# A change to a kernel

A Trainium2 kernel in raw Bass. Each change is traced through the code before it is run; then its result is given, and at the end why.

## The inputs

From the reference program:

~~~python
kernel_name = 'mk_prb_d2_jaxref_r8_b3da35'
~~~

The reference program's inputs, by name, type and shape:

~~~text
L0_attn_x: float32 [32, 256, 128]
L0_attn_latent_w: float32 [128, 36]
L0_attn_latent_b: float32 [36]
L0_attn_Wd_w: float32 [16, 128, 36]
L0_attn_Wd_b: float32 [16, 36]
L0_attn_out_w: float32 [576, 128]
L0_attn_out_b: float32 [128]
L0_ffn_Wr: float32 [128, 8]
L0_ffn_br: float32 [8]
L0_ffn_W1: float32 [8, 128, 512]
L0_ffn_b1: float32 [8, 512]
L0_ffn_W2: float32 [8, 512, 128]
L0_ffn_b2: float32 [8, 128]
L1_attn_wq: float32 [128, 128]
L1_attn_wk: float32 [128, 128]
L1_attn_wv: float32 [128, 128]
L1_attn_wgq: float32 [128, 64]
L1_attn_wgk: float32 [128, 64]
L1_attn_wgv: float32 [128, 64]
L1_attn_r_out_w: float32 [64, 128]
L1_attn_gate_local_w: float32 [16, 8]
L1_attn_gate_remote_w: float32 [16, 8]
L1_attn_w_out: float32 [128, 128]
L1_ffn_gate_w: float32 [128, 64]
L1_ffn_shared_gate_w: float32 [128, 1]
L1_ffn_shared_gate_up_w: float32 [128, 512]
L1_ffn_shared_down_w: float32 [256, 128]
L1_ffn_expert_gate_up_w: float32 [64, 128, 128]
L1_ffn_expert_down_w: float32 [64, 64, 128]
~~~

## The kernel

This version passes the check below. Parts that the changes do not touch are left out, as marked.

~~~python
from contextlib import ExitStack
import concourse.bass as bass
from concourse import mybir
F32 = mybir.dt.float32
BF16 = mybir.dt.bfloat16
U32 = mybir.dt.uint32
I32 = mybir.dt.int32
ALU = mybir.AluOpType
ACT = mybir.ActivationFunctionType
AX = mybir.AxisListType
P = 128
NEG = -1e30
EPS = 1e-5
class Batch:
    def __init__(self, pair, half):
        self.pair, self.half, self.b = pair, half, pair * 2 + half
    def next(self):
        return Batch(self.pair, 1) if self.half == 0 else Batch(self.pair + 1, 0)
def program(nc, a, out):
    x = a["L0_attn_x"]
    B, T, C = x.shape
    H, _, L = a["L0_attn_Wd_w"].shape
    E0 = a["L0_ffn_Wr"].shape[1]
    NT = B * T // P
    TILES = NT + E0
    E1 = a["L1_ffn_gate_w"].shape[1]
    IS = a["L1_ffn_shared_down_w"].shape[0]
    DL = a["L1_attn_wgq"].shape[1]
    W = 32
    NL = 64
    CHUNK = T // NL
    PAIRS = H // 2
    SCALE0 = float((C // H) ** -0.5)
    LP = 64
    XCH = 4
    TRIPLES = -(-H // 3)
    DEN = 96
    THIRD = DEN - 2 * L
    ROWS = 3 * L + 3
    LR = L + E0
    PARTS = ((0, 0, 0, L), (1, 0, L, L), (2, 0, 2 * L, THIRD), (2, THIRD, DEN + 3, L - THIRD))
    ctx = ExitStack()
    with ctx:
# ... lines 44 to 46 left out
        def sb(name, shape, dt=F32):
            return scope[0].enter_context(nc.sbuf_tensor(name, shape, dt))
        def sem(name):
            return ctx.enter_context(nc.semaphore(name))
        bank = [ctx.enter_context(nc.psum_tensor(f"bank{i}", [P, 512], F32)) for i in range(4)]
        bankA, bankB = bank[0], bank[1]
        bankY = bank[2:4]
        bankS = ctx.enter_context(nc.psum_tensor("bankS", [P, 2, 512], F32))
        bankT = ctx.enter_context(nc.psum_tensor("bankT", [P, 2, 512], F32))
# ... lines 56 to 68 left out
        NB = T // W
# ... lines 70 to 112 left out
        KF = F0 // P
        TILES = NT + E0
        WC = 2 * F0 + KF
# ... lines 116 to 140 left out
        xs_d = nc.dram_tensor("xs_sorted", [TILES * P, C], F32).ap()
        ys_d = nc.dram_tensor("ys_sorted", [TILES * P, C], F32).ap()
# ... lines 143 to 186 left out
        scope[0] = ctx
        CAP = 64
        IE = a["L1_ffn_expert_down_w"].shape[1]
        GE = 8
        NG = E1 // GE
        RW = C + E1
        slot_i = sb("slot_i", [CAP, 1], I32)
        slot_f = sb("slot_f", [CAP, 2])
        full_tiles = sb("full_tiles", [E1, CAP, NT])
        tile_row = sb("tile_row", [E1, 2, CAP])
        tile_at = sb("tile_at", [CAP, E1])
        row_at = sb("row_at", [CAP, E1], I32)
        ridx = sb("ridx", [CAP, 2, GE], I32)
        cg = sb("cg", [CAP, 2, GE, P])
        below = sb("below", [CAP, GE, P])
        tok = sb("tok", [CAP, 2, GE])
        dump = sb("dump", [CAP, GE])
        sidx = sb("sidx", [CAP, 2, GE], I32)
        xg = sb("xg", [CAP, 2, GE, RW])
        xgT = sb("xgT", [P, 2, GE * CAP])
        wge = sb("wge", [P, 2, GE, 2 * IE])
        wde = sb("wde", [IE, 2, GE, C])
        the = sb("the", [IE, GE * CAP])
        ae = sb("ae", [IE, GE * CAP])
        wblk = sb("wblk", [CAP, 2, GE * GE])
        yo = sb("yo", [CAP, 2, GE, C])
        cnt_d = nc.dram_tensor("counts", [E1 * NT, P], F32).ap()
        PAD = P
        xtab_d = nc.dram_tensor("xtab", [B * T + PAD, C + E1], F32).ap()
        acc_d = nc.dram_tensor("acc", [B * T + PAD, C], F32).ap()
        names = """consts zeroed zeroed1 w_in x_in0 x_in1 bn stats_done var rstd_done xn_done xn_kept xnT_ps xnT_sb kv_ps kv_sb
        q_ps q_sb s_ps red_done mT_ps mT_sb st_ps exp_done av_done rz_done y_sb zt_ps zt_sb out_ps xa_done cst dumped passed xs_zero rt ex0 rk_ps staged scat0 scat1 te_done xs_in0 xs_in1 w1_sb xsT_ps xsT_sb h_ps h_act h_dve
        yt_ps yt_sb ys_out0 ys_out1 yg_t x1_all te_go w1_in pads
        yg0 yg1 gidx x1_done bn1 stats1 var1 rstd1 xn1_done tT_ps tT_sb xp_done qk_ps rt_ps rt_sb qx_done kt_sb g_ps g_sb gk_sb
        rstep M_done ex_in ex_done tab_done cnt_ps cnt_sb v_ps v_sb s2_ps red2 sub_done exp2 tr_done shg_ps shu_ps tanh_sh
        sh1_done sh_sb shd_ps av_ps rd_done remn_done rem2_ps gate_ps gate_sb comb aT_done ao_ps r1_done res_done
        tab_out0 tab_out1 res_out0 res_out1 l1_consts wprep xpr_sb slots cnt_out f4 cg_in0 cg_in1 sel sidx_done xg_in0 xg_in1 xgT_ps xgT_sb gu_ps
        the_sb ae1 ae_sb oe_ps wblk_sb yo_sb rix added we_in0 we_in1 tr4 m_in0 m_in1 rz_ps rzb_sb""".split()
        S = {n: sem(n) for n in names}
        x_in = [S["x_in0"], S["x_in1"]]
        block = ctx.enter_context(nc.Block())
        def passed(eng):
            eng.sem_inc(S["passed"], 1)
        NW = 15 + 4 + 2 * KF + 1
        hbank = [bankS, bankT]
        xv = x.rearrange("b (t p) c -> p (b t) c", p=P)
        LOOP = B // 2 - 1
        MAX_BEFORE = ((), (), (0,), (1,), (3,), (4,), (6,), (7,), ())
        MAX_AFTER = ((), (), (), (2,), (), (5,), (), (), ())
        DENS = ((), (), (0,), (1,), (), (2,), (3,), (), (4, 5))
        SPREAD = ((), (), (), (0,), (1,), (), (2,), (3,), (4, 5))
        @block.sync
        def _(sp):
            sp.dma_start(xa_all[:, 0:4, :], xv[:, 0:4, :]).then_inc(x_in[0], 16)
            sp.wait_ge(S["zeroed"], 5)
            for e in range(2):
# ... lines 243 to 278 left out
            sp.dma_start(sdw[:, :, :], a["L1_ffn_shared_down_w"].rearrange("(k p) c -> p k c", p=P)).then_inc(S["w1_in"], 16)
            sp.dma_start(acc_d[B * T:B * T + PAD, :], zeros[:, :]).then_inc(S["pads"], 16)
            sp.dma_start(xtab_d[B * T:B * T + PAD, 0:C], zeros[:, :]).then_inc(S["pads"], 16)
            sp.dma_start(xtab_d[B * T:B * T + PAD, C:C + E1], zeros[:, 0:E1]).then_inc(S["pads"], 16)
            def maxima(n):
                sp.wait_ge(S["mT_sb"], n.b + 1)
                for e in range(2):
                    r = LP * e + L
                    sp.dma_start(qT[r:r + 1, n.half], mT[PAIRS * e:PAIRS * (e + 1), n.half, :]).then_inc(S[f"m_in{n.half}"], 16)
# ... lines 288 to 290 left out
            def load(i, u):
                if u is not None:
                    sp.dma_start(xsb[:, u], xs_d[bass.ds((i * 2 + u) * P, P), :]).then_inc(S[f"xs_in{u}"], 16)
            def store(i, u):
                sp.wait_ge(S["yt_sb"], i * 2 + (u + 1))
                sp.dma_start(ys_d[bass.ds((i * 2 + u) * P, P), :], ysb[:, u]).then_inc(S[f"ys_out{u}"], 16)
            sp.wait_ge(S["scat0"], 16 * (NT // 2))
            sp.wait_ge(S["scat1"], 16 * (NT // 2))
# ... lines 299 to 309 left out
            def save_table(n):
                sp.wait_ge(S["tab_done"], n.b + 1)
                sp.dma_start(xtab_d[bass.ds(n.b * T, T), :].rearrange("(t p) c -> p t c", p=P), tab[:, n.half]).then_inc(S[f"tab_out{n.half}"], 16)
            def save_stream(b):
                sp.wait_ge(S["res_done"], b.b + 2)
                sp.dma_start(acc_d[bass.ds(b.b * T, T), :].rearrange("(t p) c -> p t c", p=P), res[:, b.half]).then_inc(S[f"res_out{b.half}"], 16)
            save_table(Batch(0, 0))
            with sp.Fori(0, LOOP) as i:
# ... lines 318 to 326 left out
            sp.wait_ge(S["cnt_sb"], B + 1)
            sp.dma_start(cnt_d.rearrange("(e n) p -> e (n p)", e=E1), cnt_all[:, :]).then_inc(S["cnt_out"], 16)
            def weights(g):
                u = g.half
                sp.dma_start(wge[:, u], a["L1_ffn_expert_gate_up_w"][bass.ds(g.b * GE, GE)].rearrange("e h f -> h e f")).then_inc(S[f"we_in{u}"], 16)
                sp.dma_start(wde[:, u], a["L1_ffn_expert_down_w"][bass.ds(g.b * GE, GE)].rearrange("e i h -> i e h")).then_inc(S[f"we_in{u}"], 16)
            weights(Batch(0, 0))
            weights(Batch(0, 1))
            with sp.Fori(0, NG // 2 - 1) as i:
                for g in (Batch(i, 0), Batch(i, 1)):
                    sp.wait_ge(S["oe_ps"], g.b + 1)
                    weights(g.next().next())
            sp.wait_ge(S["added"], 16 * E1)
            sp.dma_start(out.rearrange("b t c -> (b t) c"), acc_d[0:B * T, :]).then_inc(S["dumped"], 16)
            sp.wait_ge(S["dumped"], 16)
        @block.gpsimd
        def _(pool):
# ... lines 344 to 383 left out
            def chain(ins):
                nonlocal made
                made += 1
                ins.then_inc(S["cst"], 1)
                pool.wait_ge(S["cst"], made)
            def keep(v, op, fill, base, pattern, step):
                chain(pool.affine_select(out=v, in_=v, compare_op=op, fill=fill, base=base, pattern=pattern, channel_multiplier=step))
# ... lines 391 to 410 left out
            def stage_a(n):
                pool.wait_ge(S["stats_done"], n.b + 1)
                passed(pool)
                pool.tensor_scalar(rstd[:, 0], mv[:, :, 1], EPS, None, ALU.add).then_inc(S["var"], 1)
                pool.wait_ge(S["var"], n.b + 1)
                pool.tensor_tensor(rstd[:, 1], rstd[:, 0], halfneg[:, :], ALU.pow).then_inc(S["rstd_done"], 1)
                pool.wait_ge(S["xn_done"], n.b + 1)
                pool.tensor_copy(xn_all[:, bass.ds(n.b * 2, 2), :], xn[:, n.half]).then_inc(S["xn_kept"], 1)
            stage_a(Batch(0, 0))
            with pool.Fori(0, LOOP) as i:
# ... lines 421 to 425 left out
            def scatter(i, u, first):
                n = i * 2 + u
                if not first:
                    pool.wait_ge(S[f"scat{u}"], i * 16)
                pool.tensor_copy(stage_x[:, u, :], xn_all[:, bass.ds(n, 1), :].rearrange("p a c -> p (a c)"))
                pool.tensor_copy(stage_p[:, u, :], pos_all[:, bass.ds(n, 1)]).then_inc(S["staged"], 1)
                pool.wait_ge(S["staged"], n + 1)
                passed(pool)
                pool.indirect_dma_start(out=xs_d, out_offset=bass.IndirectOffsetOnAxis(ap=stage_p[:, u, :], axis=0),
                                        in_=stage_x[:, u, :], in_offset=None).then_inc(S[f"scat{u}"], 16)
            for u in range(2):
                scatter(0, u, True)
            with pool.Fori(1, NT // 2) as i:
                for u in range(2):
                    scatter(i, u, False)
            pool.wait_ge(S["ys_out0"], 16 * (TILES // 2))
            pool.wait_ge(S["ys_out1"], 16 * (TILES // 2))
# ... lines 443 to 447 left out
            def gather(m):
                u = m.half
                pool.tensor_copy(idx_g[:, u, :], pos_all[:, bass.ds(m.b * 2, 2)])
                pool.tensor_copy(gate_g[:, u, :], gate_all[:, bass.ds(m.b * 2, 2)]).then_inc(S["gidx"], 1)
                pool.wait_ge(S["gidx"], m.b + 1)
                passed(pool)
                for t in range(2):
                    pool.indirect_dma_start(out=yg[:, u, t, :], out_offset=None, in_=ys_d,
                                            in_offset=bass.IndirectOffsetOnAxis(ap=idx_g[:, u, t:t + 1], axis=0)).then_inc(S[f"yg{u}"], 16)
            def deviation(n):
                pool.wait_ge(S["stats1"], n.b + 1)
                passed(pool)
                pool.tensor_scalar(rstd[:, 0], mv[:, :, 1], EPS, None, ALU.add).then_inc(S["var1"], 1)
                pool.wait_ge(S["var1"], n.b + 1)
                pool.tensor_tensor(rstd[:, 1], rstd[:, 0], halfneg[:, :], ALU.pow).then_inc(S["rstd1"], 1)
            gather(Batch(0, 0))
            gather(Batch(0, 1))
            deviation(Batch(0, 0))
            with pool.Fori(0, LOOP) as i:
                for b in (Batch(i, 0), Batch(i, 1)):
                    deviation(b.next())
                    gather(b.next().next())
            deviation(Batch(LOOP, 1))
            pool.iota(slot_i[:, :], pattern=[[0, 1]], base=0, channel_multiplier=1).then_inc(S["slots"], 1)
            for u in range(2):
                pool.wait_ge(S[f"res_out{u}"], 16 * (B // 2) + 16)
                pool.wait_ge(S[f"tab_out{u}"], 16 * (B // 2) + 16)
            pool.wait_ge(S["cnt_out"], 16)
            pool.wait_ge(S["f4"], 1)
            def count_rows(g):
                u = g.half
                pool.tensor_copy(ridx[:, u, :], row_at[:, bass.ds(g.b * GE, GE)]).then_inc(S["rix"], 1)
                pool.wait_ge(S["rix"], g.b + 1)
                passed(pool)
                for e in range(GE):
                    pool.indirect_dma_start(out=cg[:, u, e, :], out_offset=None, in_=cnt_d,
                                            in_offset=bass.IndirectOffsetOnAxis(ap=ridx[:, u, e:e + 1], axis=0)).then_inc(S[f"cg_in{u}"], 16)
            def token_rows(g):
                u = g.half
                pool.wait_ge(S["sidx_done"], g.b + 1)
                passed(pool)
                for e in range(GE):
                    pool.indirect_dma_start(out=xg[:, u, e, :], out_offset=None, in_=xtab_d,
                                            in_offset=bass.IndirectOffsetOnAxis(ap=sidx[:, u, e:e + 1], axis=0)).then_inc(S[f"xg_in{u}"], 16)
            def add_rows(g):
                u = g.half
                pool.wait_ge(S["yo_sb"], g.b + 1)
                passed(pool)
                for e in range(GE):
                    pool.indirect_dma_start(out=acc_d, out_offset=bass.IndirectOffsetOnAxis(ap=sidx[:, u, e:e + 1], axis=0),
                                            in_=yo[:, u, e, :], in_offset=None, compute_op=ALU.add).then_inc(S["added"], 16)
                    pool.wait_ge(S["added"], (g.b * GE + (e + 1)) * 16)
                    passed(pool)
            def step4(g, n):
                if n:
                    count_rows(n)
                    token_rows(n)
                if g:
                    add_rows(g)
            step4(None, Batch(0, 0))
            with pool.Fori(0, NG // 2 - 1) as i:
                step4(Batch(i, 0), Batch(i, 1))
                step4(Batch(i, 1), Batch(i + 1, 0))
            step4(Batch(NG // 2 - 1, 0), Batch(NG // 2 - 1, 1))
            step4(Batch(NG // 2 - 1, 1), None)
        @block.vector
        def _(dve):
            def stats0(n, chunks):
                if chunks:
                    dve.wait_ge(x_in[1], 16 * chunks)
                else:
                    dve.wait_ge(x_in[0], 16)
                passed(dve)
                for t in range(2):
                    ins = dve.bn_stats(stats[:, t, :], xa_all[:, bass.ds(n.b * 2 + t, 1), :].rearrange("p a c -> p (a c)"))
                ins.then_inc(S["bn"], 1)
                dve.wait_ge(S["bn"], n.b + 1)
                passed(dve)
                for t in range(2):
                    ins = dve.bn_aggr(mv[:, t, :], stats[:, t, :])
                ins.then_inc(S["stats_done"], 1)
            def norm(n, prior):
                u = n.half
                if prior:
                    dve.wait_ge(S["xn_kept"], n.b - 1)
                    dve.wait_ge(S["xnT_ps"], n.b - 1)
                dve.wait_ge(S["rstd_done"], n.b + 1)
                dve.wait_ge(S["stats_done"], n.b + 1)
                for t in range(2):
                    ins = dve.tensor_scalar(xn[:, u, t, :], xa_all[:, bass.ds(n.b * 2 + t, 1), :].rearrange("p a c -> p (a c)"),
                                            mv[:, t, 0:1], rstd[:, 1, t:t + 1], ALU.subtract, ALU.mult)
                ins.then_inc(S["xn_done"], 1)
            def kv(n):
                u = n.half
                dve.wait_ge(S["kv_ps"], n.b + 1)
                for e in range(2):
                    r = slice(LP * e, LP * (e + 1))
                    dve.tensor_scalar(kT[r, u, e, :], bankB[r, 0:T], lb[r, 0:1], None, ALU.add)
                values = bankB[:, 256:256 + 2 * LR].rearrange("p (t l) -> p t l", t=2)
                for j, l0, r0, w in PARTS:
                    dve.tensor_copy(vaug[:, u, :, j, r0:r0 + w], values[:, :, l0:l0 + w])
                dve.tensor_copy(lg_all[:, bass.ds(n.b * 2, 2), :],
                                values[:, :, L:LR]).then_inc(S["kv_sb"], 1)
            def red(n, g):
                dve.wait_ge(S["s_ps"], n.b * PAIRS + (g + 1))
                dve.tensor_reduce(mneg[:, n.half, 0, :, g], bankS[:, :, 0:128], AX.X, ALU.max, negate=True)
                dve.tensor_reduce(mneg[:, n.half, 1, :, g], bankS[:, :, 128:384], AX.X, ALU.max,
                                  negate=True).then_inc(S["red_done"], 1)
            def denominators(b, k):
                dens = slice(DEN, DEN + min(3, H - 3 * k))
                dve.wait_ge(S["av_done"], b.b * H + min(3 * k + 3, H))
                dve.reciprocal(rz[dens, k % 2, :], bankY[k % 2][dens, 0:T]).then_inc(S["rz_done"], 1)
            def normalise(b, k):
                dve.wait_ge(S["rz_ps"], b.b * TRIPLES + (k + 1))
                dve.tensor_copy(rzb[0:ROWS, k % 2, :], bankY[k % 2][0:ROWS, T:2 * T]).then_inc(S["rzb_sb"], 1)
                dve.wait_ge(S["rzb_sb"], b.b * TRIPLES + (k + 1))
                dve.tensor_tensor(zT[0:ROWS, b.half, k, :], bankY[k % 2][0:ROWS, 0:T], rzb[0:ROWS, k % 2, :], ALU.mult).then_inc(S["y_sb"], 1)
            def resid(b):
                dve.wait_ge(S["out_ps"], b.b + 1)
                dve.tensor_tensor(xa_all[:, bass.ds(b.b * 2, 2), :], bankB[:, 0:2 * C].rearrange("p (t c) -> p t c", t=2),
                                  xa_all[:, bass.ds(b.b * 2, 2), :], ALU.add).then_inc(S["xa_done"], 1)
            def step(b, n, m):
                for g in range(1, PAIRS + 1):
# ... lines 571 to 604 left out
            def link(ins):
                nonlocal done
                done += 1
                ins.then_inc(S["rt"], 1)
                dve.wait_ge(S["rt"], done)
            def cast(v, shape):
                return v.to_broadcast(shape)
# ... lines 612 to 647 left out
            def expert_tile(i, u, first):
                j = i * 2 + u
                e = dve.value_load(te_i[0:1, bass.ds(j, 1)], min_val=0, max_val=E0 - 1)
                if not first:
                    dve.wait_ge(S["h_dve"], j - 1)
                dve.tensor_copy(w1b[:, u, :], wall[:, bass.ds(e, 1), 0:F0 + KF].rearrange("p a c -> p (a c)")).then_inc(S["w1_sb"], 1)
                dve.wait_ge(S["w1_sb"], j + 1)
                dve.wait_ge(S["h_ps"], j + 1)
# ... lines 656 to 682 left out
            dve.tensor_scalar(sdw[:, :, :], sdw[:, :, :], 0.5, None, ALU.mult).then_inc(S["wprep"], 1)
            def norm1(n, prior):
                u = n.half
                dve.wait_ge(S[f"yg{u}"], n.pair * 32 + 32)
# ... lines 687 to 700 left out
            def norm1_end(n):
                u = n.half
                dve.wait_ge(S["rstd1"], n.b + 1)
                dve.wait_ge(S["stats1"], n.b + 1)
                dve.wait_ge(S[f"tab_out{u}"], n.pair * 16 + 16)
                for t in range(2):
                    ins = dve.tensor_scalar(tab[:, u, t, 0:C], xa_all[:, bass.ds(n.b * 2 + t, 1), :].rearrange("p a c -> p (a c)"),
                                            mv[:, t, 0:1], rstd[:, 1, t:t + 1], ALU.subtract, ALU.mult)
                ins.then_inc(S["xn1_done"], 1)
            def pool_latents(n):
                dve.wait_ge(S["tT_sb"], n.b * 2 + 1)
                dve.tensor_reduce(xp[:, n.half, :], xT1[:, n.half, :].rearrange("p (n k) -> p n k", k=CHUNK), AX.X,
                                  ALU.add).then_inc(S["xp_done"], 1)
            def spread(dst, src):
                return dve.tensor_tensor(dst, src.rearrange("p (n q) -> p n q", q=W).unsqueeze(2).to_broadcast([P, NB, 4, W]),
                                         headcol[:, :].unsqueeze(1).unsqueeze(3).to_broadcast([P, NB, 4, W]), ALU.mult)
            def queries(n):
                dve.wait_ge(S["qk_ps"], n.b + 1)
                spread(qx[:, n.half], bank[1][:, 0:T]).then_inc(S["qx_done"], 1)
            RSTEPS = 4
# ... lines 721 to 749 left out
            def latents(n):
                u = n.half
                dve.wait_ge(S["g_ps"], n.b + 1)
                spread(gqx[:, u], bank[2][:, 0:T])
                dve.tensor_tensor(gvx[:, u], bank[2][:, 320:320 + 2 * DL].rearrange("p (k c) -> p k c", k=2),
                                  quadcol[:, 0:DL].unsqueeze(1).to_broadcast([P, 2, DL]), ALU.mult).then_inc(S["g_sb"], 1)
            def count(n):
                u = n.half
                dve.wait_ge(S["cnt_sb"], n.b + 1)
                dve.wait_ge(S["cnt_ps"], n.b + 1)
                dve.tensor_scalar(carry[:, u, :], bank[3][0:E1, T - 1:T], carry[:, 1 - u, :], None, ALU.add)
                dve.tensor_scalar(cnt_all[:, bass.ds(n.b * T, T)], bank[3][0:E1, 0:T], carry[:, 1 - u, :], None, ALU.add).then_inc(S["cnt_sb"], 1)
            def values(n):
                for k in range(2):
                    dve.wait_ge(S["v_ps"], n.b * 2 + (k + 1))
                    dve.tensor_tensor(vx[:, n.half, 4 * k:4 * k + 4, :], bank[k][:, :].rearrange("p (n c) -> p n c", c=C),
                                      quadcol[:, :].unsqueeze(1).to_broadcast([P, 4, C]), ALU.mult).then_inc(S["v_sb"], 1)
            def shift(b, g):
                k = g % 2
                s = (bankS, bankT)[k][:, :, 0:6 * NL].rearrange("p b (g k) -> p b g k", k=NL)
                dve.wait_ge(S["s2_ps"], b.b * 4 + (g + 1))
                dve.tensor_reduce(mxs[:, k, :].rearrange("p (b g) -> p b g", b=2), s, AX.X, ALU.max).then_inc(S["red2"], 1)
                dve.wait_ge(S["red2"], b.b * 4 + (g + 1))
                if g >= 2:
                    dve.wait_ge(S["tr_done"], b.b * 4 + (g - 1))
                dve.tensor_tensor(pr[:, k, :].rearrange("p (b g k) -> p b g k", b=2, k=NL), s,
                                  mxs[:, k, :].rearrange("p (b g) -> p b g", b=2).unsqueeze(3).to_broadcast([P, 2, 6, NL]),
                                  ALU.subtract).then_inc(S["sub_done"], 1)
            def turn(b, g):
                dve.wait_ge(S["exp2"], b.b * 4 + (g + 1))
                dve.transpose(pt[:, 2 * g:2 * g + 2].rearrange("p b g k q -> p (b g k q)"), pr[:, g % 2, :]).then_inc(S["tr_done"], 1)
            def shared(b):
                dve.wait_ge(S["tanh_sh"], b.b + 1)
                h = shT[:, :, :].rearrange("p k t -> p (k t)")
                dve.scalar_tensor_tensor(h, tsh[:, :], 1.0, bank[0][:, :], ALU.add, ALU.mult).then_inc(S["sh1_done"], 1)
                dve.wait_ge(S["sh1_done"], b.b + 1)
                dve.wait_ge(S["shu_ps"], b.b + 1)
                dve.tensor_tensor(h, h, bank[1][:, :], ALU.mult).then_inc(S["sh_sb"], 1)
            def finish_remote(b):
                dve.wait_ge(S["av_ps"], b.b + 1)
                dve.reciprocal(rdr[:, :], bank[3][0:DL, T:2 * T]).then_inc(S["rd_done"], 1)
                dve.wait_ge(S["rd_done"], b.b + 1)
                dve.tensor_tensor(remn[:, :], bank[3][0:DL, 0:T], rdr[:, :], ALU.mult).then_inc(S["remn_done"], 1)
                dve.reciprocal(rdl[:, :], bank[2][:, T:2 * T])
# ... lines 794 to 813 left out
            def step1(b, n, m):
# ... lines 815 to 843 left out
                if b:
                    finish(b)
            norm1(Batch(0, 0), False)
            norm1_end(Batch(0, 0))
            step1(None, Batch(0, 0), Batch(0, 1))
            with dve.Fori(0, LOOP) as i:
                step1(Batch(i, 0), Batch(i, 1), Batch(i + 1, 0))
                step1(Batch(i, 1), Batch(i + 1, 0), Batch(i + 1, 1))
# ... lines 852 to 854 left out
            def link4(ins):
                nonlocal steps4
                steps4 += 1
                ins.then_inc(S["sel"], 1)
                dve.wait_ge(S["sel"], steps4)
            for u in range(2):
                dve.wait_ge(S[f"res_out{u}"], 16 * (B // 2) + 16)
                dve.wait_ge(S[f"tab_out{u}"], 16 * (B // 2) + 16)
            dve.wait_ge(S["cnt_sb"], B + 1)
            dve.wait_ge(S["slots"], 1)
            dve.tensor_copy(slot_f[:, 0:1], slot_i[:, :])
            link4(dve.tensor_scalar(slot_f[:, 1:2], slot_i[:, :], float(NT), None, ALU.mult))
            link4(dve.tensor_tensor(full_tiles[:, :, :],
                                    cnt_all[:, :].rearrange("e (n p) -> e n p", p=P)[:, :, P - 1].unsqueeze(1).to_broadcast([E1, CAP, NT]),
                                    iota_f[0:E1, 0:CAP].unsqueeze(2).to_broadcast([E1, CAP, NT]), ALU.is_le))
            link4(dve.tensor_reduce(tile_row[:, 0, :], full_tiles[:, :, :], AX.X, ALU.add))
            link4(dve.tensor_scalar(tile_row[:, 0, :], tile_row[:, 0, :], float(NT - 1), None, ALU.min))
            dve.tensor_scalar(tile_row[:, 1, :], tile_row[:, 0, :], slot_f[:, 1:2], None, ALU.add).then_inc(S["tr4"], 1)
            dve.wait_ge(S["tr4"], 2)
            dve.tensor_scalar(tile_at[:, :], bank[0][0:CAP, 0:E1], float(P), None, ALU.mult)
            dve.tensor_copy(row_at[:, :], bank[0][0:CAP, E1:2 * E1]).then_inc(S["f4"], 1)
            dve.wait_ge(S["f4"], 1)
            def slots(g):
                u = g.half
                at = steps4
                dve.wait_ge(S[f"cg_in{u}"], g.pair * (16 * GE) + 16 * GE)
                dve.tensor_scalar(below[:, :, :], cg[:, u], slot_f[:, 0:1], None, ALU.is_le).then_inc(S["sel"], 1)
                dve.wait_ge(S["sel"], g.b * 4 + (at + 1))
                dve.tensor_reduce(tok[:, 0, :], below[:, :, :], AX.X, ALU.add).then_inc(S["sel"], 1)
                dve.wait_ge(S["sel"], g.b * 4 + (at + 2))
                dve.tensor_tensor(tok[:, 1, :], tok[:, 0, :], tile_at[:, bass.ds(g.b * GE, GE)], ALU.add).then_inc(S["sel"], 1)
                dve.wait_ge(S["sel"], g.b * 4 + (at + 3))
                dve.tensor_scalar(dump[:, :], tok[:, 1, :], float(B * T), slot_f[:, 0:1], ALU.is_ge, ALU.mult).then_inc(S["sel"], 1)
                dve.wait_ge(S["sel"], g.b * 4 + (at + 4))
                dve.tensor_tensor(sidx[:, u, :], tok[:, 1, :], dump[:, :], ALU.add).then_inc(S["sidx_done"], 1)
            def experts(g):
                u = g.half
                dve.wait_ge(S[f"xg_in{u}"], g.pair * (16 * GE) + 16 * GE)
                dve.tensor_copy(wblk[:, u, :].rearrange("p (e k) -> p e k", k=GE), xg[:, u, :, bass.ds(g.b * GE + C, GE)]).then_inc(S["wblk_sb"], 1)
                dve.wait_ge(S["the_sb"], g.b + 1)
                dve.scalar_tensor_tensor(ae[:, :], the[:, :], 1.0, bank[2][0:IE, :], ALU.add, ALU.mult).then_inc(S["ae1"], 1)
                dve.wait_ge(S["ae1"], g.b + 1)
                dve.tensor_tensor(ae[:, :], ae[:, :], bank[3][0:IE, :], ALU.mult).then_inc(S["ae_sb"], 1)
                dve.wait_ge(S["oe_ps"], g.b + 1)
                dve.wait_ge(S["wblk_sb"], g.b + 1)
                for k in range(2):
                    diag = wblk[:, u, 4 * k * (GE + 1):4 * k * (GE + 1) + 3 * (GE + 1) + 1:GE + 1]
                    ins = dve.scalar_tensor_tensor(yo[:, u, 4 * k:4 * k + 4, :], bankS[0:CAP, k, :].rearrange("p (e c) -> p e c", c=C), 0.5,
                                                   diag.unsqueeze(2).to_broadcast([CAP, 4, C]), ALU.mult, ALU.mult)
                ins.then_inc(S["yo_sb"], 1)
            def step4(g, n):
                if n:
                    slots(n)
                if g:
                    experts(g)
            step4(None, Batch(0, 0))
            with dve.Fori(0, NG // 2 - 1) as i:
                step4(Batch(i, 0), Batch(i, 1))
                step4(Batch(i, 1), Batch(i + 1, 0))
            step4(Batch(NG // 2 - 1, 0), Batch(NG // 2 - 1, 1))
            step4(Batch(NG // 2 - 1, 1), None)
        @block.scalar
        def _(act):
            def xnt(n):
                act.wait_ge(S["xnT_ps"], n.b + 1)
                act.copy(xnT[:, n.half, :], bankA[:, 0:T]).then_inc(S["xnT_sb"], 1)
            def qevac(n, r):
                act.wait_ge(S["q_ps"], n.b * 4 + (r + 1))
                for k in range(2):
                    j = 2 * r + k
                    act.activation(qT[:, n.half, j, :], bankA[:, k * T:(k + 1) * T], ACT.Identity,
                                   bias=bd[:, j:j + 1]).then_inc(S["q_sb"], 1)
            def mt(n):
                act.wait_ge(S["mT_ps"], n.b + 1)
                act.copy(mT[:, n.half, :], bankA[0:H, 0:T]).then_inc(S["mT_sb"], 1)
            def probs(b, g):
                for e in range(2):
                    h = 2 * g + e
                    act.wait_ge(S["st_ps"], b.b * H + (h + 1))
                    if h >= 4:
                        act.wait_ge(S["av_done"], b.b * H + (h - 3))
                    act.activation(pT[:, h % 4, :], bankT[:, e, 0:384], ACT.Exp, scale=SCALE0).then_inc(S["exp_done"], 1)
            def step(b, n):
                for g in range(PAIRS):
                    probs(b, g)
                    if n and g == 0:
                        xnt(n)
                    if n and 1 <= g <= 4:
                        qevac(n, g - 1)
                if n:
                    mt(n)
# ... lines 946 to 958 left out
            def expert_tile(i, u):
                j = i * 2 + u
                act.wait_ge(S["xsT_ps"], j + 1)
                act.copy(xsT[:, u, :], bank[u][:, 0:P]).then_inc(S["xsT_sb"], 1)
                act.wait_ge(S["h_ps"], j + 1)
                for k in range(KF // 2):
                    ins = act.activation(hT[:, u, k, :], hbank[u][:, 0, k * P:(k + 1) * P], ACT.Relu,
                                         bias=w1b[:, u, F0 + k:F0 + k + 1])
                ins.then_inc(S["h_act"], 1)
# ... lines 968 to 971 left out
            def soft(b, g):
                act.wait_ge(S["sub_done"], b.b * 4 + (g + 1))
                act.activation(pr[:, g % 2, :], pr[:, g % 2, :], ACT.Exp, scale=SCALE1).then_inc(S["exp2"], 1)
            def xt1(n):
                act.wait_ge(S["tT_ps"], n.b + 1)
                act.copy(xT1[:, n.half, :], bank[0][:, 0:T]).then_inc(S["tT_sb"], 1)
                act.copy(xr[:, n.half], bank[0][:, 0:T].rearrange("p (n q) -> p n q", q=W).unsqueeze(2).to_broadcast([P, NB, 4, W])).then_inc(S["tT_sb"], 1)
            def xp1(n):
                act.wait_ge(S["xp_done"], n.b + 1)
                act.copy(xpr[:, n.half], xp[:, n.half, :].rearrange("p (n q) -> p n q", q=W).unsqueeze(2).to_broadcast([P, 2, 4, W])).then_inc(S["xpr_sb"], 1)
            def keys(n):
                u = n.half
                act.wait_ge(S["qx_done"], n.b + 1)
                act.copy(qs[:, u, :], bank[1][:, 0:T])
                for g in range(4):
                    q = slice(W * g, W * g + W)
                    ins = act.copy(km[q, u, g, W:W + T], bank[1][q, T:2 * T])
                ins.then_inc(S["kt_sb"], 1)
            def latent_keys(n):
                act.wait_ge(S["g_sb"], n.b + 1)
                for g in range(2):
                    q = slice(W * g, W * g + W)
                    ins = act.copy(gkm[q, n.half, g, :], bank[2][q, 256:256 + NL])
                ins.then_inc(S["gk_sb"], 1)
            def route(n):
                act.wait_ge(S["ex_in"], n.b + 1)
                act.activation(exl[:, :, :], shl[:, :, :], ACT.Exp)
                act.activation(tsg[:, :], lg1[:, :, E1], ACT.Tanh, scale=0.5).then_inc(S["ex_done"], 1)
            def shared(b):
                act.wait_ge(S["shg_ps"], b.b + 1)
                act.activation(tsh[:, :], bank[0][:, :], ACT.Tanh, scale=0.5).then_inc(S["tanh_sh"], 1)
            def gate(b):
                act.wait_ge(S["gate_ps"], b.b + 1)
                act.activation(tg[:, :, :].rearrange("p k t -> p (k t)"), bank[0][:, :], ACT.Tanh, scale=0.5).then_inc(S["gate_sb"], 1)
# ... lines 1006 to 1030 left out
            step1(Batch(LOOP, 1), None)
            def experts(g):
                u = g.half
                act.wait_ge(S["xgT_ps"], g.b + 1)
                act.copy(xgT[:, u, :], bank[1][:, :]).then_inc(S["xgT_sb"], 1)
                act.wait_ge(S["gu_ps"], g.b + 1)
                act.activation(the[:, :], bank[2][0:IE, :], ACT.Tanh, scale=0.5).then_inc(S["the_sb"], 1)
            with act.Fori(0, NG // 2) as i:
                experts(Batch(i, 0))
                experts(Batch(i, 1))
        @block.tensor
        def _(pe):
            def xnt(n):
                pe.wait_ge(S["xn_done"], n.b + 1)
                for t in range(2):
                    ins = pe.transpose(bankA[:, t * P:(t + 1) * P], xn[:, n.half, t, :], ident[:, :])
                ins.then_inc(S["xnT_ps"], 1)
            def kv(n, prior):
                u = n.half
                pe.wait_ge(S["xnT_sb"], n.b + 1)
                if prior:
                    pe.wait_ge(S["xa_done"], n.b)
                pe.matmul(bankB[:, 0:T], lw[:, :, :].rearrange("p e l -> p (e l)"), xnT[:, u, :], start=True, stop=True)
                for t in range(2):
                    tok = xnT[:, u, t * P:(t + 1) * P]
                    o = bankB[:, 256 + t * LR:256 + (t + 1) * LR]
                    pe.matmul(o, tok, lwr[:, :], start=True, stop=False)
                    ins = pe.matmul(o, ones[:, :], lbrow[:, :], start=False, stop=True)
                ins.then_inc(S["kv_ps"], 1)
            def qproj(n, r):
                if r >= 1:
                    pe.wait_ge(S["q_sb"], n.b * PAIRS + 2 * r)
                for k in range(2):
                    ins = pe.matmul(bankA[:, k * T:(k + 1) * T], wd[:, 2 * r + k, :, :].rearrange("p e l -> p (e l)"),
                                    xnT[:, n.half, :], start=True, stop=True)
                ins.then_inc(S["q_ps"], 1)
            def diagonal(s, mask):
                return pe.matmul(s[:, 0:384].rearrange("p (k t) -> p k t", t=P)[:, 0:3:2, :], identb[:, :],
                          mask[:, :].unsqueeze(1).to_broadcast([P, 2, P]), start=False, stop=True)
            def smax(n, g):
                u = n.half
                pe.wait_ge(S["q_sb"], n.b * PAIRS + (g + 1))
                if g == 0:
                    pe.wait_ge(S["kv_sb"], n.b + 1)
                pe.wait_ge(S["red_done"], n.b * PAIRS + (g + 1))
                for e in range(2):
                    s = bankS[:, e, :]
                    pe.matmul(s[:, 0:128], qT[:, u, g, 0:P], kT[:, u, e, 0:P], start=True, stop=False)
                    pe.matmul(s[:, 128:384], qT[:, u, g, P:T], kT[:, u, e, :], start=False, stop=False)
                    ins = diagonal(s, maskq)
                ins.then_inc(S["s_ps"], 1)
            def mt(n):
                pe.wait_ge(S["red_done"], n.b * PAIRS + (PAIRS + 1))
                pe.wait_ge(S["q_sb"], n.b * PAIRS + PAIRS)
                passed(pe)
                for t in range(2):
                    ins = pe.transpose(bankA[0:H, t * P:(t + 1) * P], mneg[:, n.half, t].rearrange("p e j -> p (e j)"), ident[:, :])
                ins.then_inc(S["mT_ps"], 1)
# ... lines 1089 to 1101 left out
            def av(b, h):
                u, k = b.half, h // 3
                y = bankY[k % 2]
                if h % 3 == 0:
                    pe.wait_ge(S["y_sb"], b.b * TRIPLES + (k + 1))
                pe.wait_ge(S["exp_done"], b.b * H + (h + 1))
                p = pT[:, h % 4, :]
                last = h % 3 == 2 or h == H - 1
                pe.matmul(y[:, 0:T], vaug[:, u, 0, h % 3, :], p[:, 0:256], start=(h % 3 == 0), stop=False)
                pe.matmul(y[:, P:T], vaug[:, u, 1, h % 3, :], p[:, 256:384], start=False, stop=last).then_inc(S["av_done"], 1)
            def spread(b, k):
                dens = slice(DEN, DEN + min(3, H - 3 * k))
                pe.wait_ge(S["rz_done"], b.b * TRIPLES + (k + 1))
                pe.matmul(bankY[k % 2][:, T:2 * T], headsel[dens, :], rz[dens, k % 2, :], start=True, stop=True).then_inc(S["rz_ps"], 1)
            def outp(b):
                for t in range(2):
                    o = bankB[:, t * C:(t + 1) * C]
                    pe.matmul(o, ones[:, :], ob[:, :], start=True, stop=False)
                    for k in range(TRIPLES):
                        if t == 0:
                            if k == TRIPLES - 2:
                                spread(b, k)
                                spread(b, k + 1)
                            pe.wait_ge(S["y_sb"], b.b * TRIPLES + (k + 3))
                        ins = pe.matmul(o, zT[0:ROWS, b.half, k, t * P:(t + 1) * P], ow[0:ROWS, k, :], start=False, stop=(k == TRIPLES - 1))
                ins.then_inc(S["out_ps"], 1)
# ... lines 1128 to 1174 left out
            def expert_tile(i, u, first):
# ... lines 1176 to 1193 left out
                pe.matmul(bankY[u][:, 0:C], ones[:, :], b2row[:, bass.ds(e, 1), :].rearrange("p a c -> p (a c)"),
                          start=False, stop=True).then_inc(S["yt_ps"], 1)
            for u in range(2):
                expert_tile(0, u, True)
# ... lines 1198 to 1200 left out
            def scores(b, g):
# ... lines 1202 to 1216 left out
                ins.then_inc(S["s2_ps"], 1)
            def xt1(n, prior):
                pe.wait_ge(S["xn1_done"], n.b + 1)
                if prior:
                    pe.wait_ge(S["gate_sb"], n.b)
                passed(pe)
                for t in range(2):
                    ins = pe.transpose(bank[0][:, t * P:(t + 1) * P], tab[:, n.half, t, 0:C], ident[:, :])
                ins.then_inc(S["tT_ps"], 1)
            def qk(n, prior):
                u = n.half
                pe.wait_ge(S["tT_sb"], n.b * 2 + 2)
                if prior:
                    pe.wait_ge(S["r1_done"], n.b)
                for k in range(2):
                    ins = pe.matmul(bank[1][:, k * T:(k + 1) * T], wqk[:, k, :], xT1[:, u, :], start=True, stop=True)
                ins.then_inc(S["qk_ps"], 1)
                for t in range(2):
                    c = 256 + t * (E1 + 1)
                    ins = pe.matmul(bank[0][:, c:c + E1 + 1], xT1[:, u, t * P:(t + 1) * P], gw[:, :], start=True, stop=True)
                ins.then_inc(S["rt_ps"], 1)
            def latents(n, prior):
                u = n.half
                if prior:
                    pe.wait_ge(S["res_done"], n.b)
                pe.wait_ge(S["xpr_sb"], n.b + 1)
                pe.matmul(bank[2][:, 0:T], wgqk[:, 0, :], xT1[:, u, :], start=True, stop=True)
                pe.matmul(bank[2][:, T:T + NL], wgqk[:, 1, :], xp[:, u, :], start=True, stop=True)
                for k in range(2):
                    ins = pe.matmul(bank[2][:, 320 + k * DL:320 + (k + 1) * DL], xpr[:, u, k].rearrange("p r q -> p (r q)"), wgv[:, :], start=True, stop=True)
                ins.then_inc(S["g_ps"], 1)
            def count(n):
                pe.wait_ge(S["M_done"], n.b + 1)
                pe.matmul(bank[3][0:E1, 0:T], mb[:, n.half, 0, :], upto[:, :, :].rearrange("p k t -> p (k t)"), start=True, stop=False)
                pe.matmul(bank[3][0:E1, P:T], mb[:, n.half, 1, :], upto[:, 0, :], start=False, stop=True).then_inc(S["cnt_ps"], 1)
            def values(n):
                u = n.half
                pe.wait_ge(S["kt_sb"], n.b + 1)
                pe.wait_ge(S["rt_sb"], n.b + 1)
                for k in range(2):
                    for j in range(4):
                        ins = pe.matmul(bank[k][:, j * C:(j + 1) * C], xr[:, u, 4 * k + j].rearrange("p r q -> p (r q)"), wv[:, :], start=True, stop=True)
                    ins.then_inc(S["v_ps"], 1)
            def shared_up(b, last):
                u = b.half
                pe.wait_ge(S["v_sb"], b.b * 2 + (2 if last else 4))
                for k in range(2):
                    for j in range(2):
                        c = (2 * k + j) * P
                        ins = pe.matmul(bank[k][:, j * T:(j + 1) * T], sgu[:, c:c + P], xT1[:, u, :], start=True, stop=True)
                    ins.then_inc(S[("shg_ps", "shu_ps")[k]], 1)
# ... lines 1268 to 1331 left out
            step1(Batch(LOOP, 1), None)
            pe.wait_ge(S["tr4"], 1)
            pe.transpose(bank[0][0:CAP, 0:E1], tile_row[:, 0, :], ident[0:E1, 0:E1])
            pe.transpose(bank[0][0:CAP, E1:2 * E1], tile_row[:, 1, :], ident[0:E1, 0:E1]).then_inc(S["tr4"], 1)
            def experts(g):
                u = g.half
                pe.wait_ge(S[f"xg_in{u}"], g.pair * (16 * GE) + 16 * GE)
                passed(pe)
                for e in range(GE):
                    ins = pe.transpose(bank[1][:, e * CAP:(e + 1) * CAP], xg[:, u, e, 0:C], ident[0:CAP, 0:CAP])
                ins.then_inc(S["xgT_ps"], 1)
                pe.wait_ge(S["xgT_sb"], g.b + 1)
                pe.wait_ge(S[f"we_in{u}"], g.pair * 32 + 32)
                for k in range(2):
                    for e in range(GE):
                        ins = pe.matmul(bank[2 + k][0:IE, e * CAP:(e + 1) * CAP], wge[:, u, e, k * IE:(k + 1) * IE],
                                        xgT[:, u, e * CAP:(e + 1) * CAP], start=True, stop=True)
                ins.then_inc(S["gu_ps"], 1)
                pe.wait_ge(S["ae_sb"], g.b + 1)
                passed(pe)
                for e in range(GE):
                    ins = pe.matmul(bankS[0:CAP, e // 4, (e % 4) * C:(e % 4 + 1) * C], ae[:, e * CAP:(e + 1) * CAP],
                                    wde[:, u, e, :], start=True, stop=True)
                ins.then_inc(S["oe_ps"], 1)
            with pe.Fori(0, NG // 2) as i:
                experts(Batch(i, 0))
                experts(Batch(i, 1))
_INS = ['L0_attn_x', 'L0_attn_latent_w', 'L0_attn_latent_b', 'L0_attn_Wd_w', 'L0_attn_Wd_b', 'L0_attn_out_w',
# ... lines 1360 to 1363 left out
def kernel(**inputs):
# ... lines 1365 to 1370 left out
    for name in _INS:
        v = _np.ascontiguousarray(inputs[name])
        arrays[f"in_{name}"] = v
        aps[name] = nc.dram_tensor(f"in_{name}", v.shape, _mybir.dt.from_np(v.dtype), kind="ExternalInput").ap()
    shape = inputs["L0_attn_x"].shape
    out = nc.dram_tensor("out_x", shape, _mybir.dt.float32, kind="ExternalOutput").ap()
# ... lines 1377 to 1380 left out
~~~

## The check

Each version is built for the chip and then run in the instruction-level simulator with its race detector on. The run must end, and the outputs must be finite and agree with the reference within bounds. A version can fail by a data race, a semaphore race, a deadlock, NaN or inf, wrong values, a read of memory that it has not written, or a refusal by the build. The simulator fills memory that was never written with NaN and refuses most reads of bytes that still belong to an earlier tile.

## Change 1, to the kernel above

~~~diff
--- before.py
+++ after.py
@@ -202,6 +202,7 @@
         tok = sb("tok", [CAP, 2, GE])
         dump = sb("dump", [CAP, GE])
         sidx = sb("sidx", [CAP, 2, GE], I32)
+        aidx = sb("aidx", [CAP, 2, GE], I32)
         xg = sb("xg", [CAP, 2, GE, RW])
         xgT = sb("xgT", [P, 2, GE * CAP])
         wge = sb("wge", [P, 2, GE, 2 * IE])
@@ -221,7 +222,7 @@
         rstep M_done ex_in ex_done tab_done cnt_ps cnt_sb v_ps v_sb s2_ps red2 sub_done exp2 tr_done shg_ps shu_ps tanh_sh
         sh1_done sh_sb shd_ps av_ps rd_done remn_done rem2_ps gate_ps gate_sb comb aT_done ao_ps r1_done res_done
         tab_out0 tab_out1 res_out0 res_out1 l1_consts wprep xpr_sb slots cnt_out f4 cg_in0 cg_in1 sel sidx_done xg_in0 xg_in1 xgT_ps xgT_sb gu_ps
-        the_sb ae1 ae_sb oe_ps wblk_sb yo_sb rix added we_in0 we_in1 tr4 m_in0 m_in1 rz_ps rzb_sb""".split()
+        the_sb ae1 ae_sb oe_ps wblk_sb yo_sb rix added aidx_done we_in0 we_in1 tr4 m_in0 m_in1 rz_ps rzb_sb""".split()
         S = {n: sem(n) for n in names}
         x_in = [S["x_in0"], S["x_in1"]]
         block = ctx.enter_context(nc.Block())
@@ -474,42 +475,57 @@
                 pool.wait_ge(S[f"tab_out{u}"], 16 * (B // 2) + 16)
             pool.wait_ge(S["cnt_out"], 16)
             pool.wait_ge(S["f4"], 1)
-            def count_rows(g):
-                u = g.half
-                pool.tensor_copy(ridx[:, u, :], row_at[:, bass.ds(g.b * GE, GE)]).then_inc(S["rix"], 1)
+            def rows_of(g):
+                pool.tensor_copy(ridx[:, g.half, :], row_at[:, bass.ds(g.b * GE, GE)]).then_inc(S["rix"], 1)
                 pool.wait_ge(S["rix"], g.b + 1)
                 passed(pool)
-                for e in range(GE):
-                    pool.indirect_dma_start(out=cg[:, u, e, :], out_offset=None, in_=cnt_d,
-                                            in_offset=bass.IndirectOffsetOnAxis(ap=ridx[:, u, e:e + 1], axis=0)).then_inc(S[f"cg_in{u}"], 16)
-            def token_rows(g):
+            def count_row(g, e):
                 u = g.half
+                pool.indirect_dma_start(out=cg[:, u, e, :], out_offset=None, in_=cnt_d,
+                                        in_offset=bass.IndirectOffsetOnAxis(ap=ridx[:, u, e:e + 1], axis=0)).then_inc(S[f"cg_in{u}"], 16)
+            def slots_ready(g):
                 pool.wait_ge(S["sidx_done"], g.b + 1)
                 passed(pool)
-                for e in range(GE):
-                    pool.indirect_dma_start(out=xg[:, u, e, :], out_offset=None, in_=xtab_d,
-                                            in_offset=bass.IndirectOffsetOnAxis(ap=sidx[:, u, e:e + 1], axis=0)).then_inc(S[f"xg_in{u}"], 16)
-            def add_rows(g):
+            def token_row(g, e):
                 u = g.half
+                pool.indirect_dma_start(out=xg[:, u, e, :], out_offset=None, in_=xtab_d,
+                                        in_offset=bass.IndirectOffsetOnAxis(ap=sidx[:, u, e:e + 1], axis=0)).then_inc(S[f"xg_in{u}"], 16)
+            def add_row(g, e):
+                u = g.half
+                pool.indirect_dma_start(out=acc_d, out_offset=bass.IndirectOffsetOnAxis(ap=aidx[:, u, e:e + 1], axis=0),
+                                        in_=yo[:, u, e, :], in_offset=None, compute_op=ALU.add).then_inc(S["added"], 16)
+            def step4(g, n2, n3):
+                if n3:
+                    rows_of(n3)
+                if n2:
+                    slots_ready(n2)
                 pool.wait_ge(S["yo_sb"], g.b + 1)
                 passed(pool)
                 for e in range(GE):
-                    pool.indirect_dma_start(out=acc_d, out_offset=bass.IndirectOffsetOnAxis(ap=sidx[:, u, e:e + 1], axis=0),
-                                            in_=yo[:, u, e, :], in_offset=None, compute_op=ALU.add).then_inc(S["added"], 16)
+                    add_row(g, e)
+                    if n2:
+                        token_row(n2, e)
+                    if n3:
+                        count_row(n3, e)
                     pool.wait_ge(S["added"], (g.b * GE + (e + 1)) * 16)
                     passed(pool)
-            def step4(g, n):
-                if n:
-                    count_rows(n)
-                    token_rows(n)
-                if g:
-                    add_rows(g)
-            step4(None, Batch(0, 0))
-            with pool.Fori(0, NG // 2 - 1) as i:
-                step4(Batch(i, 0), Batch(i, 1))
-                step4(Batch(i, 1), Batch(i + 1, 0))
-            step4(Batch(NG // 2 - 1, 0), Batch(NG // 2 - 1, 1))
-            step4(Batch(NG // 2 - 1, 1), None)
+            for b in range(3):
+                g = Batch(b // 2, b % 2)
+                rows_of(g)
+                if b:
+                    slots_ready(Batch(0, b - 1))
+                for e in range(GE):
+                    count_row(g, e)
+                    if b:
+                        token_row(Batch(0, b - 1), e)
+            with pool.Fori(0, NG // 2 - 2) as i:
+                step4(Batch(i, 0), Batch(i + 1, 0), Batch(i + 1, 1))
+                step4(Batch(i, 1), Batch(i + 1, 1), Batch(i + 2, 0))
+            L4 = NG // 2 - 2
+            step4(Batch(L4, 0), Batch(L4 + 1, 0), Batch(L4 + 1, 1))
+            step4(Batch(L4, 1), Batch(L4 + 1, 1), None)
+            step4(Batch(L4 + 1, 0), None, None)
+            step4(Batch(L4 + 1, 1), None, None)
         @block.vector
         def _(dve):
             def stats0(n, chunks):
@@ -874,9 +890,13 @@
             dve.tensor_scalar(tile_at[:, :], bank[0][0:CAP, 0:E1], float(P), None, ALU.mult)
             dve.tensor_copy(row_at[:, :], bank[0][0:CAP, E1:2 * E1]).then_inc(S["f4"], 1)
             dve.wait_ge(S["f4"], 1)
-            def slots(g):
+            def keep_slots(g):
+                dve.tensor_copy(aidx[:, g.half, :], sidx[:, g.half, :]).then_inc(S["aidx_done"], 1)
+            def slots(g, prior):
                 u = g.half
                 at = steps4
+                if prior:
+                    dve.wait_ge(S["aidx_done"], g.b - 1)
                 dve.wait_ge(S[f"cg_in{u}"], g.pair * (16 * GE) + 16 * GE)
                 dve.tensor_scalar(below[:, :, :], cg[:, u], slot_f[:, 0:1], None, ALU.is_le).then_inc(S["sel"], 1)
                 dve.wait_ge(S["sel"], g.b * 4 + (at + 1))
@@ -887,8 +907,10 @@
                 dve.tensor_scalar(dump[:, :], tok[:, 1, :], float(B * T), slot_f[:, 0:1], ALU.is_ge, ALU.mult).then_inc(S["sel"], 1)
                 dve.wait_ge(S["sel"], g.b * 4 + (at + 4))
                 dve.tensor_tensor(sidx[:, u, :], tok[:, 1, :], dump[:, :], ALU.add).then_inc(S["sidx_done"], 1)
-            def experts(g):
+            def experts(g, prior):
                 u = g.half
+                if prior:
+                    dve.wait_ge(S["added"], (g.b - 1) * (16 * GE))
                 dve.wait_ge(S[f"xg_in{u}"], g.pair * (16 * GE) + 16 * GE)
                 dve.tensor_copy(wblk[:, u, :].rearrange("p (e k) -> p e k", k=GE), xg[:, u, :, bass.ds(g.b * GE + C, GE)]).then_inc(S["wblk_sb"], 1)
                 dve.wait_ge(S["the_sb"], g.b + 1)
@@ -902,16 +924,19 @@
                     ins = dve.scalar_tensor_tensor(yo[:, u, 4 * k:4 * k + 4, :], bankS[0:CAP, k, :].rearrange("p (e c) -> p e c", c=C), 0.5,
                                                    diag.unsqueeze(2).to_broadcast([CAP, 4, C]), ALU.mult, ALU.mult)
                 ins.then_inc(S["yo_sb"], 1)
-            def step4(g, n):
-                if n:
-                    slots(n)
-                if g:
-                    experts(g)
-            step4(None, Batch(0, 0))
-            with dve.Fori(0, NG // 2 - 1) as i:
-                step4(Batch(i, 0), Batch(i, 1))
-                step4(Batch(i, 1), Batch(i + 1, 0))
-            step4(Batch(NG // 2 - 1, 0), Batch(NG // 2 - 1, 1))
+            def step4(n1, n3, prior=True):
+                experts(n1, prior)
+                keep_slots(n1)
+                if n3:
+                    slots(n3, True)
+            slots(Batch(0, 0), False)
+            slots(Batch(0, 1), False)
+            step4(Batch(0, 0), Batch(1, 0), False)
+            step4(Batch(0, 1), Batch(1, 1), False)
+            with dve.Fori(0, NG // 2 - 2) as i:
+                step4(Batch(i + 1, 0), Batch(i + 2, 0))
+                step4(Batch(i + 1, 1), Batch(i + 2, 1))
+            step4(Batch(NG // 2 - 1, 0), None)
             step4(Batch(NG // 2 - 1, 1), None)
         @block.scalar
         def _(act):
~~~

### Trace

1. The hunks in order.
- New SBUF buffer `aidx` [64, 2, 8] int32, 64 bytes per partition.
- New semaphore `aidx_done`.
- Pool: whole-batch helpers become `rows_of`, `count_row`, `slots_ready`, `token_row` and `add_row`, touching `ridx`, `cg`, `xg`, `yo`, `acc_d`. `add_row` takes its offsets from `aidx` where `sidx` was used. `step4(g, n2, n3)` interleaves adds for g, token rows for g+2 and counts for g+3. The prologue covers batches 0 to 2; the loop is `Fori(0, NG // 2 - 2)` with four peeled steps.
- Vector: `keep_slots` copies `sidx` to `aidx`. `slots` waits on `aidx_done`, and `experts` waits on `added`. `step4(n1, n3)` runs experts(n1), keep_slots(n1), slots(n1+2).

2. Legality. `aidx` is int32 in SBUF with one column per indirect offset, the same form as `sidx`. The new copy is int32 to int32 on VectorE. Values stay near B*T+64, far below 2^24, where the Trainium skill's "VectorE: DVE Perf Modes" says integers pass exactly. Growth is 64 bytes per partition. One more semaphore joins a list of roughly 150.

3. Does `rows_of` overwrite `ridx` under a pending gather? At pool step g, `rows_of(g+3)` writes the half last read by the counts of g+1. Step g-1 passed `slots_ready(g+1)`, that is sidx_done >= g+2. `slots(g+1)` first waits for the full `cg_in`, so those gathers had landed. In the prologue at b=2, `ridx` half 0 is rewritten after b=1 waited sidx_done >= 1, which needs cg_in0 >= 128. Ordered.

4. Is `cg` reused safely? `count_row(3, e)` at step 0 writes half 1, last read by slots(1). `slots_ready(2)` needs sidx_done >= 3, later than slots(1) on the vector queue and past its `sel` waits. At b=2, count_row(2) writes half 0 after sidx_done >= 2. The waits at 128 and then 256 cannot be met by the wrong batch, since each next 128 is issued only after the earlier wait was passed.

5. `xg` reuse: `token_row(g+2)` writes the half of g. Pool has passed yo_sb >= g+1. That follows the vector copy to `wblk` (wait `wblk_sb`) and the PE transposes (xgT_ps, xgT_sb, gu_ps, the_sb). Both waits on `xg_in` for g are behind it as well. `wge` and `wde` reloads still go by `oe_ps`, which is untouched.

6. `sidx` reuse: slots(g+2) rewrites the half of g. Its readers are the token gathers of g, finished at `xg_in` in experts(g), and the `keep_slots(g)` copy, finished at `aidx_done` >= (g+2)-1 = g+1. The adds no longer read `sidx`. The read of `sidx` in keep_slots(g) is behind sidx_done, the pool gathers and the `xg_in` wait, so the same-engine read after write has its semaphore chain.

7. `yo` and the overwrite of `aidx`: experts(2) waits added >= 1*128, which means all eight adds of batch 0. experts(3) waits 256. Adds are issued one at a time, each with its own wait, so no other DMA fills the count. Writing `yo` or `aidx` half 0 for batch 2 therefore follows batch 0's adds.

8. Deadlock? Pool step 0 needs sidx_done >= 3. Vector runs slots(0), slots(1), experts(0), keep_slots(0), slots(2). slots(2) needs cg_in0 >= 256, issued in the prologue's b=2 part, which needs only sidx_done >= 2. experts(0) needs token rows 0, issued at b=1. Pool step 0 then releases added = 128 for experts(2), and experts(1) has no `added` wait. A middle step 4: experts(4) waits added >= 384, given by pool step 2, whose `slots_ready(4)` comes from vector step 2. No cycle.

9. Scratch `below`, `tok`, `dump`: slots(1) follows slots(0) directly, as it did in the earlier schedule. `tok[:, 0]` and `below` pass through `sel` waits before rewrite; slots(1) rewrites `tok[:, 1]` and `dump` only after its own `cg_in1` and two `sel` waits. `sel` numbers stay at + 4g + 1..4 in batch order.

10. Who guarantees that `aidx` is written before `add_row` reads it? The copy stands after `experts(n1, prior)`, whose last instruction does `ins.then_inc(S["yo_sb"], 1)`. So yo_sb = g+1 can arrive before the copy starts. The pool never waits on `aidx_done`.
For pool step 0, `slots_ready(2)` requires slots(2), and that one first waits aidx_done >= 1. The copy of batch 0 is ordered through this chain. A middle step has the same chain: slots(g+2) waits aidx_done >= g+1.

11. The last steps, with NG = 8 as an example (L4 = 2).
- Pool step 5, `step4(Batch(L4, 1), Batch(L4 + 1, 1), None)`, still has slots_ready(7), which implies aidx_done >= 6 and covers batch 5.
- Pool step 6 is `step4(Batch(L4 + 1, 0), None, None)`. It waits only for yo_sb >= 7, then issues `add_row(6, 0)` reading `aidx[:, 0, 0:1]`.
- On VectorE, `step4(Batch(NG // 2 - 1, 0), None)` issues experts(6), then the copy into `aidx[:, 0]`, with no slots after it.
No semaphore lies between the copy's completion and the pool's read. Step 7 differs in one way: by then the pool has waited yo_sb >= 8, but the copy for batch 7 still follows that increment.

12. Could another pool wait cover it? Step 6's other waits are `added` counts, raised by its own adds. The preceding pool step saw sidx_done >= 8, raised by slots(7) before experts(6), so also before copy 6. Nothing closes it. If the pool gets ahead, the offsets of batch 4 would be used, giving wrong values; in either case the accesses are unordered.

13. The argument holds for any NG, since the two final pool steps always have n2 = None. The omitted lines do not touch this section.

14. Weighing. Steps 3 to 9 close with real waits. Step 10 holds only through `slots_ready(n2)`, and step 11 removes it for the last two batches. The write of `aidx` on VectorE against the offset read of the pool's indirect DMA is unordered on every schedule, so the race detector should report it before any comparison of values. The forecast is a data race on `aidx`.

Verdict before the run: it fails with a data race (chance of passing: 5 in 100).

### Result

The version failed with a data race.

~~~text
RaceCondition: Single-core race (core 0)
READ(aidx) without proper synchronization with prior op WRITE(aidx) which is DVE instruction #3618, but this READ is only synchronized with DVE instructions through #3617.
Prior Instruction I-2878 : DVE TensorCopy out=[dt.int32@aidx_set:[[16, 64], [1, 8]]] in=[dt.int32@sidx_set:[[16, 64], [1, 8]]]  update:S[aidx_done]++1
Current Instruction I-1283 :  PL DMACopy out=[dt.float32@acc_set:[[128, 8320], [1, 128]]] in=[dt.float32@yo_set:[[2048, 64], [1, 128]], dt.int32@aidx_set:[[16, 64], [1, 1]], R[Pool_last_index_1281]] queue=qPoolDynamic mode=Copy oob_is_err=True cce_op=AluOpType.add single_packet=False ant_dge_precooked=False  update:S[added]+=16
~~~

## Trying a fix

Step 11 found it: DVE #3618 is the `TensorCopy` into `aidx`, and `yo_sb` covers DVE only through #3617 for the Pool add. The repair must order that copy before `add_row`; a pool wait on `aidx_done` covers every batch without `slots_ready`.

~~~diff
--- before.py
+++ after.py
@@ -501,4 +501,5 @@
                     slots_ready(n2)
                 pool.wait_ge(S["yo_sb"], g.b + 1)
+                pool.wait_ge(S["aidx_done"], g.b + 1)
                 passed(pool)
                 for e in range(GE):
~~~

`keep_slots(g)` raises `aidx_done` to g.b + 1 on completion, so the new wait orders every offset read after its copy, including the last two batches. The copy waits for nothing after `experts(g)`, so no cycle arises. The remaining risk is that the first race hid another fault in the interleaved gathers, or that the last two `aidx_done` increments are judged unordered; both look unlikely. Chance of passing: 86 in 100.

The patched version passed the check.

The run confirms that a pool wait on `aidx_done` removes the reported race and that no other fault appears in the check; the patched version was not run on a chip. The patch cures the fault and keeps the interleaving. It gives up only the overlap of the adds' start with the copy. Copying before the increment of `yo_sb` would be another place to mend, not run.

## Why change 1 failed

The rule that decides the case is that a read must be ordered after the completion of the write, and an increment raised before the write gives no such order. The Trainium skill's "Trainium Architecture — The Big Picture" says engines run in parallel and synchronize only through semaphores, so a chip could be harmed too.

Before the change the adds read `sidx`, whose completion the pool had already awaited through `sidx_done`.

The trace in hindsight. Step 11 decided it, with step 10 finding the missing wait and step 12 excluding other cover. The passing run shows that, in the simulator, the closed doubts on `ridx`, `cg`, `xg`, `sidx`, `yo` and deadlock in steps 3 to 9 raised no fault in the patched version. The stale offsets of step 12 were not observed in any run.

To carry over. When a change puts a write behind the increment that its reader waits on, find for every step the wait that covers that write. In a software pipeline this includes the peeled last steps, where a wait for a later batch may be absent.
